# A change to a kernel

A Trainium2 kernel in raw Bass. Each change is traced through the code before it is run; then its result is given, and at the end why.

## The inputs

From the reference program:

~~~python
kernel_name = 'mk_cond_seq_d4_seqx_r4_b946c6'
~~~

The reference program's inputs, by name, type and shape:

~~~text
x: float32 [4, 512, 256]
cond_1024: float32 [4, 256]
L0_cond_norm1_w: float32 [256]
L0_cond_film1_w: float32 [256, 512]
L0_cond_film1_b: float32 [512]
L0_cond_q_w: float32 [256, 256]
L0_cond_q_b: float32 [256]
L0_cond_k_w: float32 [256, 256]
L0_cond_k_b: float32 [256]
L0_cond_v_w: float32 [256, 256]
L0_cond_v_b: float32 [256]
L0_cond_proj_w: float32 [256, 256]
L0_cond_proj_b: float32 [256]
L0_cond_norm2_w: float32 [256]
L0_cond_film2_w: float32 [256, 512]
L0_cond_film2_b: float32 [512]
L0_cond_mlp_w1: float32 [256, 1024]
L0_cond_mlp_b1: float32 [1024]
L0_cond_mlp_w2: float32 [1024, 256]
L0_cond_mlp_b2: float32 [256]
L1_cond_mat_qkv_w: float32 [768, 256]
L1_cond_q_bias: float32 [256]
L1_cond_v_bias: float32 [256]
L1_cond_scale_mul: float32 [1, 16, 1, 1]
L1_cond_proj_w: float32 [256, 256]
L1_cond_proj_b: float32 [256]
L1_cond_ada_w: float32 [1536, 256]
L1_cond_ada_b: float32 [1536]
L1_cond_fc1_w: float32 [1024, 256]
L1_cond_fc1_b: float32 [1024]
L1_cond_fc2_w: float32 [256, 1024]
L1_cond_fc2_b: float32 [256]
L2_cond_Wqkv: float32 [256, 768]
L2_cond_bqkv: float32 [768]
L2_cond_Wproj: float32 [256, 256]
L2_cond_bproj: float32 [256]
L2_cond_W1: float32 [256, 1024]
L2_cond_b1: float32 [1024]
L2_cond_W2: float32 [1024, 256]
L2_cond_b2: float32 [256]
L2_cond_Wt: float32 [256, 1536]
L2_cond_bt: float32 [1536]
L2_cond_g1: float32 [256]
L2_cond_be1: float32 [256]
L2_cond_g2: float32 [256]
L2_cond_be2: float32 [256]
L3_cond_ln_g: float32 [256]
L3_cond_ln_b: float32 [256]
L3_cond_Wg: float32 [256, 256]
L3_cond_bg: float32 [256]
L3_cond_Wb: float32 [256, 256]
L3_cond_bb: float32 [256]
L3_cond_Wqkv: float32 [768, 256]
L3_cond_bqkv: float32 [768]
L3_cond_Wp: float32 [256, 256]
L3_cond_bp: float32 [256]
L3_cond_W1: float32 [1024, 256]
L3_cond_b1: float32 [1024]
L3_cond_W2: float32 [256, 1024]
L3_cond_b2: float32 [256]
~~~

## The kernel

This version passes the check below. Parts that the changes do not touch are left out, as marked.

~~~python
from contextlib import ExitStack
import concourse.bass as bass
from concourse import mybir
F32 = mybir.dt.float32
F32R = mybir.dt.float32r
ALU = mybir.AluOpType
ACT = mybir.ActivationFunctionType
AX_X = mybir.AxisListType.X
LAYERS, BATCH, TOK, DIM, HID = 4, 4, 512, 256, 1024
HEADS, HD = 16, 16
P = 128
CH = DIM // P
TT = TOK // P
MT = HID // P
UNITS = HEADS // 4
JOBS = LAYERS * BATCH
TICKS = UNITS * TT
LEAD = 6
SHIFT_BACK = 4
RING = 7
PROBS = 12
BLK = 64
KS = BLK - 1
EPS = (1e-6, 1e-6, 1e-5, 1e-5)
SCALE = (DIM ** -0.5, 1.0, HD ** -0.5, 1.0)
C_Q, C_K, C_V, C_B1, C_MB, C_G, C_BE, N_COL = 0, 2, 4, 6, 14, 22, 26, 30
R_PB, R_FB, R_LB, POST_ROWS = 0, DIM, 2 * DIM, 3 * DIM
GATE_ROWS = 2 * DIM
LAYER_ROWS = POST_ROWS + GATE_ROWS
R_QK, R_SM, HEAD_ROWS = 0, 2 * DIM, 2 * DIM + HEADS
def layer(j):
    return j // BATCH
def batch(j):
    return j % BATCH
def multi(j):
    return layer(j) > 0
def bounded(j):
    return layer(j) == 1
def paired(kind, u):
    return layer(u // UNITS) == (1 if kind == "scores" else LAYERS - 1)
def direct(j):
    return layer(j) in (0, LAYERS - 1)
CODE = {"s": "scores", "m": "max", "a": "av", "t": "shift", "g": "gmax", "u": "shift1", "K": "stack", "C":
# ... lines 44 to 60 left out
    if kind in ("load_mod", "modrow", "mod"):
        return [(l, i) for l in layers for i in range(mod_rows(l))]
    if kind in ("load_w1", "load_qkv"):
# ... lines 64 to 69 left out
    if kind in ("scores0", "soft0", "pT0"):
        return [(j, t) for j in range(BATCH) for t in range(TT)]
    if kind in ("qktok", "qkss", "qknorm"):
        return [(j, t) for j in many[:BATCH] for t in range(TT)]
    if kind in ("qkroot", "qkrs", "gmax", "shift1"):
        return [(j, i) for j in many[:BATCH] for i in range({"gmax": 16, "shift1": 2}.get(kind, 1))]
    if kind in ("final", "store", "gatefix"):
# ... lines 77 to 81 left out
def mod_rows(l):
    return 2 if l < LAYERS - 1 else 1
TURNS = (
# ... lines 85 to 124 left out
def plan_steps():
    turn = {kind: iter(sequence(kind)) for kind in CODE.values()}
    plan = []
    for token in " ".join(TURNS).split():
        code = token.rstrip("0123456789")
        for _ in range(int(token[len(code):] or 1)):
            plan.append((CODE[code], *next(turn[CODE[code]])))
    return plan
PLAN = plan_steps()
RINGED = ("hT1", "v", "qktok", "q", "k", "max", "shift", "gmax", "shift1", "oT1", "oT2", "proj", "hT2", "fc1",
          "fc2a", "fc2", "gate", "modrow", "mod", "pT0", "fold", "scores", "scores0")
NTH, USE, USES = {}, {}, []
# ... lines 137 to 151 left out
PIECES = [s for s in PLAN if s[0].startswith("split")]
EARLY = [("split_qkv", 0, i) for i in range(3)] + [("split_wp", 0, 0)] + [("hT1", 0, i) for i in range(CH)]
WARM, WARM_Q = 12, 5
# ... lines 155 to 174 left out
def nth(kind, a, i=0):
    return NTH[(kind, a, i)]
def use(kind, a, i=0):
    return USE[(kind, a, i)] + 1
def cond_blocks_kernel(nc, x, cond, cols, rows, wqkv, wp, w1, w2, wmod, wgate, out):
    x_v = x.rearrange("b (t p) d -> p b t d", p=P)
    out_v = out.rearrange("b (t p) d -> p b t d", p=P)
    with ExitStack() as ctx:
        def sb(name, shape, dt=F32):
            return ctx.enter_context(nc.sbuf_tensor(name, shape, dt))
        def over(name, shape):
            return nc.alloc_sbuf_tensor_at(name, shape, F32, offset=nc.sbuf_base - 4 * shape[1] * shape[2])
        def rounded(name, shape, back):
            return nc.alloc_sbuf_tensor_at(name, shape, F32R, offset=nc.sbuf_base - back)
        def sem(name):
            return ctx.enter_context(nc.semaphore(name))
        X = sb("X", [P, BATCH * TT, DIM])
        unit = sb("unit", [P, P], F32R)
        ident = unit[:, :].bitcast(F32)
        colv = sb("colv", [P, LAYERS, N_COL])
        rowp = sb("rowp", [P, POST_ROWS])
        rowg = sb("rowg", [BATCH, GATE_ROWS])
        rowh = sb("rowh", [P, HEAD_ROWS])
        condT = sb("condT", [P, CH, BATCH])
        condS = sb("condS", [P, CH, BATCH])
        smrow = rowh[:, R_SM:R_SM + HEADS]
        raised = colv[0:64, 1, C_Q:C_Q + 1]
        of_head = colv[:, LAYERS - 1, C_B1:C_B1 + 4]
        wqkv_h = sb("wqkv_h", [P, CH, 3 * DIM], F32R)
        wqkv_l = sb("wqkv_l", [P, CH, 3 * DIM], F32R)
        wp_h = sb("wp_h", [P, CH, DIM], F32R)
        wp_l = sb("wp_l", [P, CH, DIM], F32R)
        w1_h = sb("w1_h", [P, CH, HID], F32R)
        w1_l = sb("w1_l", [P, CH, HID], F32R)
        w2_h = sb("w2_h", [P, MT, DIM], F32R)
        w2_l = sb("w2_l", [P, MT, DIM], F32R)
        wmod_s = sb("wmod_s", [P, CH, 2 * DIM])
        modr = sb("modr", [P, 4, BATCH])
        mods = sb("mods", [P, 2, 4, BATCH])
        modb = sb("modb", [P, 2, 4, BATCH])
        raw = sb("raw", [P, CH, DIM])
        gates = sb("gates", [P, 2, 2 * DIM])
        folded_l0 = rounded("folded_l0", [P, TT, DIM], 4 * TT * DIM)
        kbar = sb("kbar", [P, CH, TOK], F32R)
        tok1 = over("tok1", [P, TT, DIM])
        tok2 = sb("tok2", [P, TT, DIM])
        hT_h = sb("hT_h", [P, CH, TOK], F32R)
        hT_l = sb("hT_l", [P, CH, TOK], F32R)
        hT_f = over("hT_f", [P, CH, TOK])
        postT_h = sb("postT_h", [P, CH, TOK], F32R)
        postT_l = sb("postT_l", [P, CH, TOK], F32R)
        postT_f = over("postT_f", [P, CH, TOK])
        sq = sb("sq", [P, TOK])
        mrow = sq[0:BATCH, :]
        condE = sq[:, 0:CH * BATCH].rearrange("p (c b) -> p c b", c=CH)
        qh = sb("qh", [P, 2, TOK], F32R)
        ql = sb("ql", [P, 2, TOK], F32R)
        kh = sb("kh", [P, 2, TOK], F32R)
        kl = sb("kl", [P, 2, TOK], F32R)
        SQ = [sb(f"SQ{i}", [P, 2, TOK], F32R) for i in range(4)]
        SK = [sb(f"SK{i}", [P, 2, TOK], F32R) for i in range(4)]
        VW = HEADS * (HD + 1)
        V, folded_h = [], []
        for i in range(2):
            V.append(sb(f"V{i}", [P, TT, VW + 16]))
            folded_h.append(rounded(f"folded_h{i}", [P, TT, VW + 16], 4 * TT * (VW + 16)))
# ... lines 241 to 261 left out
        def folded_v(b):
            return folded_h[b % 2][:, :, 0:DIM], (folded_l1 if b % 2 else folded_l0)[:, :, :]
        nm0, nb0, sum0, rc0 = [small[:, n, :] for small in [sb("small", [P, 4, TT])] for n in range(4)]
        grow = nc.dram_tensor("gate_rows", (LAYERS - 1, BATCH, GATE_ROWS), F32, kind="Internal").ap()
        AVB = ctx.enter_context(nc.psum_tensor("AVB", [P, TOK], F32))
        rings = ctx.enter_context(nc.psum_tensor("rings", [P, RING * TOK], F32))
        ring = [rings[:, TOK * i:TOK * i + TOK] for i in range(RING)]
        def double(kind, a, i):
            first = USE[(kind, a, i - i % 2)]
            return paired(kind, a) and USE[(kind, a, i - i % 2 + 1)] == first + 1 and first % RING < RING - 1
        def two_banks(kind, a, i):
            first = USE[(kind, a, i)] % RING
            return rings[:, TOK * first:TOK * first + 2 * TOK].rearrange("p (n k) -> p n k", n=2)
        def bank(kind, a, i=0):
            return ring[USE[(kind, a, i)] % RING]
# ... lines 277 to 294 left out
        cond_in, cols_in, rows_in = sem("cond_in"), sem("cols_in"), sem("rows_in")
        raw_in, in_w2 = sem("raw_in"), sem("in_w2")
        in_mod = [sem(f"in_mod{i}") for i in range(2)]
        in_gate, in_rowp, in_rowg = sem("in_gate"), sem("in_rowp"), sem("in_rowg")
# ... lines 299 to 301 left out
        warm_ready = sem("warm_ready")
        cond_ready = sem("cond_ready")
        vb_ready = sem("vb_ready")
        e_ready = sem("e_ready")
# ... lines 306 to 308 left out
        gates_ready = sem("gates_ready")
        grow_out = sem("grow_out")
        gate_in = [sem(f"gate_in{i}") for i in range(2)]
        final_dve = sem("final_dve")
# ... lines 313 to 315 left out
        def STACK_IN(u):
            return 16 * 6 * ((u - UNITS * BATCH) // 4 + 1)
        def GATE_IN(j):
            return 16 * ((j - BATCH) // 2 + 1)
        def SHIFT_IN(u):
            return 16 * 2 * ((u - UNITS * BATCH) // 4 + 1)
        def slot_free(eng, u):
            if u - 4 >= UNITS * BATCH:
                eng.wait_ge(pe_ring, use("scores", u - 4, 4 * TT - 1))
        def unit_job(u):
            return u // UNITS
        def wcond(l):
            return condS if l in (1, 2) else condT
        parts_of = {"split_qkv": (wqkv_h, wqkv_l), "split_wp": (wp_h, wp_l), "split_w1": (w1_h, w1_l)}
        def part(which, kind, i):
            w = w2_h if kind == "split_w2" else parts_of[kind][0]
            if which:
                w = w2_l if kind == "split_w2" else parts_of[kind][1]
            return w[:, 2 * i:2 * i + 2, :] if kind == "split_w2" else w[:, :, DIM * i:DIM * (i + 1)]
        def piece(kind, a, i):
            n = PIECES.index((kind, a, i))
            if n < len(first_in):
                where = gT_f[:, n, :] if n < MT // 2 else probs[:, n, :]
                return where.rearrange("p (c n) -> p c n", c=CH)
            return raw[:, :, :]
        block = ctx.enter_context(nc.Block())
        @block.sync
        def _(sp):
            sp.dma_start(X[:, 0:TT, :], x_v[:, 0]).then_inc(x_in[0], 16)
            sp.dma_start(wmod_s[:, :, :], wmod[0, :, 0:2 * DIM].rearrange("(c p) n -> p c n", p=P)).then_inc(in_mod[0], 16)
            sp.dma_start(condT[:, :, :], cond.rearrange("(c p) b -> p c b", p=P)).then_inc(cond_in, 16)
            sp.dma_start(colv[:, :, :], cols).then_inc(cols_in, 16)
            for kind, a, i in PLAN:
                if (kind, a, i) == ("load_mod", 0, 0):
                    continue
                if kind in ("load_qkv", "load_wp", "load_w1", "load_w2"):
                    step = ("split" + kind[4:], a, i)
                    n = PIECES.index(step)
                    if n > len(first_in):
                        sp.wait_ge(done[PIECES[n - 1][0]], nth(*PIECES[n - 1]))
                    if kind == "load_w2":
                        src = w2[a, DIM * i:DIM * (i + 1), :]
                    else:
                        src = {"load_qkv": wqkv, "load_wp": wp, "load_w1": w1}[kind][a, :, DIM * i:DIM * (i + 1)]
                    got = raw_in if n >= len(first_in) else first_in[n]
                    sp.dma_start(piece(*step), src.rearrange("(c p) n -> p c n", p=P)).then_inc(got, 16)
                    if (kind, a, i) == ("load_qkv", 0, 2):
                        sp.dma_start(X[:, TT:2 * TT, :], x_v[:, 1]).then_inc(x_in[1], 16)
                    if (kind, a, i) == ("load_w1", 0, 3):
                        for b in range(2, BATCH):
                            sp.dma_start(X[:, b * TT:(b + 1) * TT, :], x_v[:, b]).then_inc(x_in[b], 16)
                        sp.dma_start(rowh[:, :], rows[LAYERS * LAYER_ROWS:].partition_broadcast(P)).then_inc(rows_in, 16)
                elif kind == "load_rows":
                    if a > 0:
                        sp.wait_ge(y2, nth("fc2", a * BATCH - 1, 1))
                    r = a * LAYER_ROWS
                    sp.dma_start(rowp[:, :], rows[r:r + POST_ROWS].partition_broadcast(P)).then_inc(in_rowp, 16)
                elif kind == "load_mod":
                    if a > 0 and i == 0:
                        sp.wait_ge(pe_ring, use("modrow", a - 1, mod_rows(a - 1) - 1 if a > 1 else 0))
                    elif a > 0:
                        sp.wait_ge(pe_ring, use("modrow", a, 0))
                    if (a, i) == (2, 0):
                        sp.wait_ge(pe_ring, use("gate", 1))
                    elif a == 3:
                        sp.wait_ge(pe_ring, use("gate", 2))
                    dst = qk[:, 0:2, :] if (a, i) == (0, 1) else wmod_s
                    src = wmod[a, :, 2 * DIM * i:2 * DIM * (i + 1)]
                    sp.dma_start(dst[:, :, :], src.rearrange("(c p) n -> p c n", p=P)).then_inc(in_mod[i], 16)
                elif kind == "load_gate":
                    sp.wait_ge(pe_ring, use("modrow", a, mod_rows(a) - 1))
                    if a > 1:
                        sp.wait_ge(grow_out, 16 * (a - 1))
                    sp.dma_start(wmod_s[:, :, :], wgate[a - 1].rearrange("(c p) n -> p c n", p=P)).then_inc(in_gate, 16)
                    r = a * LAYER_ROWS + POST_ROWS
                    sp.dma_start(rowg[:, :], rows[r:r + GATE_ROWS].partition_broadcast(BATCH)).then_inc(in_rowg, 16)
                elif kind == "gateout":
                    sp.wait_ge(done["gate"], nth("gate", a))
                    sp.dma_start(grow[a - 1], rowg[:, :]).then_inc(grow_out, 16)
                elif kind == "gatecast":
                    sp.wait_ge(grow_out, 16 * layer(a))
                    if a - 2 >= BATCH and layer(a - 2) < LAYERS - 1:
                        sp.wait_ge(done["fc2"], nth("fc2", a - 2, 1))
                    elif a - 2 >= BATCH:
                        sp.wait_ge(done["final"], nth("final", a - 2, TT - 1))
                    if a - 2 < BATCH:
                        sp.wait_ge(pe_ring, use("proj", 2, 1))
                    sp.dma_start(gates[:, a % 2, :], grow[layer(a) - 1, batch(a)].partition_broadcast(P)
                                 ).then_inc(gate_in[a % 2], 16)
                elif kind == "stack":
                    j, g = divmod(a, UNITS)
                    sp.wait_ge(done["k"], nth("k", j, 1))
                    sp.wait_ge(done["q"], nth("q", j, 1))
                    slot_free(sp, a)
                    sp.wait_ge(const_ready, 1)
                    for stack, parts in ((SQ[a % 4], (qh, ql, qh)), (SK[a % 4], (kh, kh, kl))):
                        for r, part in enumerate(parts):
                            src = part[2 * HD * g:2 * HD * g + 2 * HD, :, :]
                            sp.dma_start(stack[r:P:4, :, :].bitcast(F32), src.bitcast(F32)).then_inc(stacked[a % 4], 16)
                elif kind == "crow":
                    sp.wait_ge(done["shift1"], nth("shift1", unit_job(a), 1))
# ... lines 417 to 421 left out
                elif kind == "shift" and i == 1:
                    sp.wait_ge(done["shift"], nth("shift", a, i))
                    for par in range(2):
# ... lines 425 to 427 left out
                        s = cT[r:r + 8, :]
                        src = bass.AP(s.tensor, s.offset, [[P, 8], [P, 1], [1, P]]).bitcast(F32)
                        sp.dma_start(dst, s.bitcast(F32)).then_inc(shifted[a % 4], 16)
                elif kind == "store":
# ... lines 432 to 438 left out
        def _(pe):
            def claim(kind, a, i):
                n = USE[(kind, a, i)]
                if n >= RING:
                    k, b, m = USES[n - RING]
                    if k == "proj" and not direct(b):
                        pe.wait_ge(y1, nth(k, b, m) - 2 * BATCH)
                    else:
                        freed = {"hT1": hi_in["hT1"], "hT2": hi_in["hT2"], "fc2": y2, "scores0": exp0}.get(k, done.get(k))
                        if k == "fold":
                            k, b, m = ("split_qkv", 0, 2) if m == 0 else ("split_wp", 0, 0)
                            freed = done[k]
                        pe.wait_ge(freed, nth(k, b, m))
                return ring[n % RING]
            def product(out, stationary, moving, first, last):
                (sh, sl), (mh, ml) = stationary, moving
                pe.matmul(out, sh, mh, start=first, stop=False)
                pe.matmul(out, sh, ml, start=False, stop=False)
                return pe.matmul(out, sl, mh, start=False, stop=last)
            pe.wait_ge(warm_ready, 1)
            for _ in range(WARM):
                pe.matmul(ring[RING - 1][:, :], SK[0][:, 0, 0:P], SK[0][:, 0, :], start=True, stop=True)
            pe.wait_ge(const_ready, 1)
            for kind, a, i in PLAN:
                o = claim(kind, a, i) if kind in RINGED else None
                mm = None
                if (kind, a, i) == ("q", 0, 0):
                    for _ in range(WARM_Q):
                        pe.matmul(o[:, :], SK[0][:, 0, 0:P], SK[0][:, 0, :], start=True, stop=True)
                if kind in ("q", "k", "qktok", "v"):
                    pe.wait_ge(done["hT1"], nth("hT1", a, 0))
                    part = {"q": 0, "k": 1, "qktok": 1, "v": 2}[kind]
                    pe.wait_ge(done["split_qkv"], nth("split_qkv", layer(a), part))
                if kind == "modrow":
                    pe.wait_ge(in_mod[i], 16 * (a + 1))
                    pe.wait_ge(cond_ready, 1)
                    src = qk[:, 0:2, :] if (a, i) == (0, 1) else wmod_s
                    for c in range(CH):
                        mm = pe.matmul(o[0:BATCH, :], wcond(a)[:, c, :], src[:, c, :],
                                       start=(c == 0), stop=(c == CH - 1))
                elif kind == "mod":
                    pe.wait_ge(done["modrow"], nth("modrow", a, i))
                    for m in range(4):
                        mm = pe.transpose(o[:, BATCH * m:BATCH * (m + 1)], mrow[:, m * P:(m + 1) * P],
                                          ident[0:BATCH, 0:BATCH])
                elif kind == "gate":
                    pe.wait_ge(in_gate, 16 * a)
                    pe.wait_ge(cond_ready, 1)
                    for c in range(CH):
                        mm = pe.matmul(o[0:BATCH, :], wcond(a)[:, c, :], wmod_s[:, c, :],
                                       start=(c == 0), stop=(c == CH - 1))
                elif kind in ("hT1", "hT2"):
                    src = tok1 if kind == "hT1" else tok2
                    norm = "norm1" if kind == "hT1" else "norm2"
                    pe.wait_ge(done[norm], nth(norm, a))
                    for t in range(TT):
                        mm = pe.transpose(o[:, t * P:(t + 1) * P], src[:, t, i * P:(i + 1) * P], ident[:, :])
                elif kind == "v":
                    for t in range(2):
                        for c in range(CH):
                            if t == 0:
                                pe.wait_ge(done["hT1"], nth("hT1", a, c))
                            tok = (2 * i + t) * P
                            mm = product(o[:, t * DIM:(t + 1) * DIM], [h[:, c, tok:tok + P] for h in (hT_h, hT_l)],
                                         [w[:, c, 2 * DIM:3 * DIM] for w in (wqkv_h, wqkv_l)], c == 0, c == CH - 1)
                elif kind == "qktok":
                    for c in range(CH):
                        pe.wait_ge(done["hT1"], nth("hT1", a, c))
                        mm = product(o[:, :], [h[:, c, i * P:(i + 1) * P] for h in (hT_h, hT_l)],
                                     [w[:, c, 0:2 * DIM] for w in (wqkv_h, wqkv_l)], c == 0, c == CH - 1)
                elif kind in ("q", "k"):
                    off = DIM * (kind == "k") + i * P
                    if layer(a) == 1:
                        pe.wait_ge(done["qknorm"], nth("qknorm", a, TT - 1))
                        for t in range(TT):
                            mm = pe.transpose(o[:, t * P:(t + 1) * P], qk[:, t, off:off + P], ident[:, :])
                    else:
                        for c in range(CH):
# ... lines 517 to 550 left out
                elif kind == "av":
# ... lines 552 to 557 left out
                    for n in range(4):
                        pe.wait_ge(done["scores"], 4 * t + n + 1)
                        h = 4 * g + n
                        mm = pe.matmul(AVB[32 * n:32 * n + 32, :], V[j % 2][:, i, (HD + 1) * h:(HD + 1) * h + 32],
                                       probs[:, (4 * t + n) % PROBS, :],
                                       start=(i == 0), stop=(i == TT - 1))
                    mm.then_inc(pe_av, 1)
                    continue
                elif kind == "scores0":
# ... lines 567 to 600 left out
                elif kind == "oT2":
                    if a == JOBS - 1:
                        for t in range(2):
                            pe.wait_ge(done["oT1"], nth("oT1", a, 2 * i + t))
                            for c in range(CH):
                                mm = pe.transpose(o[:, DIM * c + t * P:DIM * c + (t + 1) * P],
                                                  tok2[:, 2 * i + t, c * P:(c + 1) * P], ident[:, :])
                        mm.then_inc(pe_ring, 1)
                        continue
                    pe.wait_ge(done["oT1"], nth("oT1", a, TT - 1))
# ... lines 611 to 629 left out
                elif kind in ("fc2a", "fc2"):
                    h = int(kind == "fc2")
                    for t in range(2):
                        tok = (2 * i + t) * P
                        for m in range(MT // 2):
# ... lines 635 to 637 left out
                            mm = product(o[:, t * DIM:(t + 1) * DIM], [x[:, m, tok:tok + P] for x in (gT_h, gT_l)],
                                         [w[:, h * MT // 2 + m, :] for w in (w2_h, w2_l)], m == 0, m == MT // 2 - 1)
                if mm is not None:
                    mm.then_inc(pe_ring, 1)
        @block.scalar
        def _(act):
            act.wait_ge(cond_in, 16)
            act.activation(condE[:, :, :], condT[:, :, :], ACT.Exp, scale=-1.0).then_inc(e_ready, 1)
            act.wait_ge(cols_in, 16)
            for kind, a, i in PLAN:
                if kind.startswith("split") and (kind, a, i) not in EARLY:
# ... lines 649 to 651 left out
                    if a > 0:
                        last = {"split_qkv": [("q", a * BATCH - 1, 1), ("k", a * BATCH - 1, 1), ("v", a * BATCH - 1, 1)][i % 3]
                                if a != 2 or i == 2 else ("qktok", a * BATCH - 1, TT - 1), "split_wp": ("proj", a * BATCH - 1, 1),
                                "split_w1": ("fc1", a * BATCH - 1, 2 * i + 1),
                                "split_w2": ("fc2a" if i < 2 else "fc2", a * BATCH - 1, 1)}[kind]
                        act.wait_ge(pe_ring, use(*last))
                    act.activation(part(0, kind, i), piece(kind, a, i), ACT.Copy).then_inc(w_hi, 1)
                elif kind == "headscale":
                    act.wait_ge(clip_ready, 1)
                    act.activation(smrow[:, :], smrow[:, :], ACT.Exp)
                    act.activation(raised, raised, ACT.Exp).then_inc(done[kind], 1)
                elif kind == "modrow":
                    act.wait_ge(pe_ring, use(kind, a, i))
                    if i > 0 or a > 0:
                        act.wait_ge(pe_ring, use("mod", a, 0) if i > 0 else use("mod", a - 1, mod_rows(a - 1) - 1))
                    act.activation(mrow[:, :], bank(kind, a, i)[0:BATCH, :], ACT.Copy
                                   ).then_inc(done[kind], 1)
                elif kind in ("hT1", "hT2"):
                    l, b, second = layer(a), batch(a), kind == "hT2"
                    act.wait_ge(pe_ring, use(kind, a, i))
                    act.wait_ge(done["mod"], nth("mod", l, min(int(second), mod_rows(l) - 1)))
                    n = 2 * second + i
                    if not second and a > 0 and i == 0:
                        act.wait_ge(pe_ring, use("v", a - 1, 1))
                    if second and i == 0 and POST_READ[(kind, a, i)]:
                        act.wait_ge(pe_ring, use(*POST_READ[(kind, a, i)]))
                    hi = postT_h if second else hT_h
                    full = postT_f if second else hT_f
# ... lines 680 to 683 left out
                elif kind == "v":
                    act.wait_ge(pe_ring, use(kind, a, i))
                    if i == 0 and a >= 2:
                        if multi(a - 2):
                            act.wait_ge(pe_av, nth("av", UNITS * (a - 1) - 1, TT - 1))
                        else:
                            act.wait_ge(pe_ring, use("proj", a - 2, 1))
                    src = bank(kind, a, i)
                    if multi(a):
                        if layer(a) in (1, LAYERS - 1) and batch(a) < 2 and i == 0:
# ... lines 694 to 699 left out
                    else:
                        act.activation(folded_v(a)[0][:, 2 * i:2 * i + 2, :],
                                       src[:, :].rearrange("p (t d) -> p t d", t=2), ACT.Copy).then_inc(hi_v0, 1)
                elif kind == "qkss":
                    t = nth(kind, a, i) - 1
# ... lines 705 to 707 left out
                    if (a, i) == (2 * BATCH - 1, 0):
                        act.wait_ge(pe_ring, use("mod", 2, 0))
                    act.activation(sq[:, :], qk[:, i, :], ACT.Square).then_inc(sq_ready, 1)
                elif kind == "qkroot":
                    act.wait_ge(ss_ready, nth(kind, a))
                    act.activation(rs[:, :, :], ss[:, :, :], ACT.Sqrt).then_inc(done[kind], 1)
                elif kind in ("q", "k"):
# ... lines 715 to 723 left out
                    if l == 1:
                        act.activation(hi[:, i, :], bank(kind, a, i)[:, :], ACT.Copy).then_inc(hi_qk[kind], 1)
                    else:
                        act.activation(hi[:, i, :], bank(kind, a, i)[:, :], ACT.Identity,
# ... lines 728 to 751 left out
                elif kind == "pT0":
# ... lines 753 to 755 left out
                    act.activation(pT_h[:, :, i * P:(i + 1) * P],
                                   bank(kind, a, i)[:, :].rearrange("p (k q) -> p k q", k=TT),
                                   ACT.Copy).then_inc(hi_in[kind], 1)
                elif kind == "av" and i == TT - 1:
                    act.wait_ge(pe_av, nth("av", a, i))
# ... lines 761 to 763 left out
                    if g == 0 and j == BATCH:
                        act.wait_ge(pe_ring, use("proj", j - 1, 1))
                    act.activation(oU[:, g, :], AVB[:, :], ACT.Copy).then_inc(unit_out, 1)
                elif kind == "oT2":
                    l = layer(a)
# ... lines 769 to 799 left out
                        ins.then_inc(done["fc1"], 1)
        @block.vector
        def _(dve):
            n_seq = [0]
            def link(ins):
                n_seq[0] += 1
                ins.then_inc(dve_seq, 1)
                dve.wait_ge(dve_seq, n_seq[0])
            nc.vector.memset(SK[0][:, :, :].bitcast(F32), 1.0).then_inc(warm_ready, 1)
            for i in range(1, 4):
                nc.vector.memset(SK[i][:, :, :].bitcast(F32), 1.0)
            nc.vector.memset(m16[:, :].bitcast(F32), 0.0)
            link(nc.vector.memset(mhalf[:, :], -0.5))
            dve.wait_ge(e_ready, 1)
            link(nc.vector.tensor_scalar(condE[:, :, :], condE[:, :, :], 1.0, None, ALU.add))
            link(nc.vector.reciprocal(condE[:, :, :], condE[:, :, :]))
            nc.vector.tensor_tensor(condS[:, :, :], condT[:, :, :], condE[:, :, :], ALU.mult).then_inc(cond_ready, 1)
            dve.wait_ge(cols_in, 16)
            dve.wait_ge(const_ready, 1)
            for c in range(CH):
                ins = nc.vector.tensor_scalar(vb[:, c, :], ident[:, :], 0.0, colv[:, 0, C_V + c:C_V + c + 1], ALU.mult, ALU.add)
            ins.then_inc(vb_ready, 1)
            for kind, a, i in PLAN:
                if kind == "headscale":
                    dve.wait_ge(const_ready, 1)
                    eighths = rcp[:, 0, 0:8]
                    link(nc.vector.tensor_reduce(eighths, ident[:, :].rearrange("p (n d) -> p n d", d=HD), AX_X, ALU.add))
                    link(nc.vector.tensor_tensor(of_head, eighths[:, 0:4], eighths[:, 4:8], ALU.add))
                    link(nc.vector.tensor_scalar(of_head, of_head, 0.25, None, ALU.mult))
                    nc.vector.tensor_scalar(colv[:, LAYERS - 1, C_V:C_V + 2], colv[:, LAYERS - 1, C_V:C_V + 2],
                                            DIM ** -0.5, None, ALU.mult)
                    dve.wait_ge(rows_in, 16)
                    nc.vector.tensor_scalar(raised, raised, LOG100, LOG_RAISE, ALU.min, ALU.add)
                    nc.vector.tensor_scalar(smrow[:, :], rowh[:, R_SM:R_SM + HEADS], LOG100, None, ALU.min
                                            ).then_inc(clip_ready, 1)
                elif kind == "mod":
                    l, q, n = a, a % 2, 2 * i
                    dve.wait_ge(pe_ring, use(kind, a, i))
                    if l >= 2:
                        dve.wait_ge(done["hT2"], nth("hT2", (l - 1) * BATCH - 1, CH - 1))
                    if nth(kind, a, i) > 1:
                        dve.wait_ge(done["mod"], nth(kind, a, i) - 1)
                    mb = colv[:, l, C_MB + 4 * i:C_MB + 4 * i + 4].unsqueeze(2).to_broadcast([P, 4, BATCH])
                    link(nc.vector.tensor_tensor(modr[:, :, :], bank(kind, a, i)[:, 0:4 * BATCH].rearrange(
                        "p (m b) -> p m b", b=BATCH), mb, ALU.add))
                    sc, sh = modr[:, 0:2, :], modr[:, 2:4, :]
                    g = colv[:, l, C_G + n:C_G + n + 2].unsqueeze(2).to_broadcast([P, 2, BATCH])
                    be = colv[:, l, C_BE + n:C_BE + n + 2].unsqueeze(2).to_broadcast([P, 2, BATCH])
                    if l < LAYERS - 1:
                        link(nc.vector.tensor_scalar(sc, sc, 1.0, None, ALU.add))
                    link(nc.vector.tensor_tensor(mods[:, q, n:n + 2, :], sc, g, ALU.mult))
                    link(nc.vector.tensor_tensor(sc, sc, be, ALU.mult))
                    nc.vector.tensor_tensor(modb[:, q, n:n + 2, :], sc, sh, ALU.add).then_inc(done["mod"], 1)
                elif (kind, a, i) in EARLY and kind == "hT1":
                    dve.wait_ge(hi_in[kind], nth(kind, a, i))
                    nc.vector.tensor_tensor(hT_l[:, i, :], hT_f[:, i, :], hT_h[:, i, :].bitcast(F32), ALU.subtract
                                            ).then_inc(done[kind], 1)
                elif kind == "split_wp" and a == 0:
                    dve.wait_ge(pe_ring, use("fold", 0, 1))
                    dve.wait_ge(in_rowp, 16)
                    nc.vector.tensor_tensor(rowp[:, R_PB:R_PB + DIM], bank("fold", 0, 1)[:, 0:DIM], rowp[:, R_PB:R_PB + DIM],
                                            ALU.add).then_inc(done[kind], 1)
                elif (kind, a, i) == ("split_qkv", 0, 2):
                    dve.wait_ge(pe_ring, use("fold", 0, 0))
# ... lines 864 to 870 left out
                    nc.vector.tensor_tensor(part(1, kind, i), piece(kind, a, i), part(0, kind, i).bitcast(F32), ALU.subtract
                                            ).then_inc(done[kind], 1)
                elif kind == "vones":
                    if layer(a) == 1:
                        dve.wait_ge(pe_ring, use("proj", a - 2, 1))
                        nc.vector.memset(V[a % 2][:, :, :], 1.0).then_inc(done[kind], 1)
                    else:
                        dve.wait_ge(pe_av, nth("av", UNITS * (a - 1) - 1, TT - 1))
                        sums = V[a % 2][:, :, 0:VW].rearrange("p t (h e) -> p t h e", e=HD + 1)[:, :, :, HD:HD + 1]
                        nc.vector.memset(sums, DIM ** 0.5).then_inc(done[kind], 1)
                elif kind == "gate":
                    dve.wait_ge(pe_ring, use(kind, a))
                    dve.wait_ge(in_rowg, 16 * a)
                    nc.vector.tensor_tensor(rowg[:, :], bank(kind, a)[0:BATCH, :], rowg[:, :], ALU.add
                                            ).then_inc(done["gate"], 1)
                elif kind in ("stat1", "stat2") and not (kind == "stat2" and a == JOBS - 1):
                    w = int(kind == "stat2")
                    l, b = layer(a), batch(a)
                    if w:
                        dve.wait_ge(done["proj"], nth("proj", a, 1))
                    elif l == 0:
                        dve.wait_ge(x_in[b], 16)
                    else:
                        dve.wait_ge(done["fc2"], nth("fc2", a - BATCH, 1))
                    if nth(kind, a) > 1:
                        dve.wait_ge(rstd2 if w else rstd1, nth(kind, a) - 1)
# ... lines 897 to 903 left out
                    if l == 0:
                        link(ins)
                        link(nc.vector.tensor_tensor(var[:, w, :], mv[:, w, :, 0], mv[:, w, :, 0], ALU.mult))
                        ins = nc.vector.tensor_tensor(var[:, w, :], var[:, w, :], mv[:, w, :, 1], ALU.add)
                    ins.then_inc(done[kind], 1)
                elif kind == "oT2":
# ... lines 910 to 951 left out
                elif kind == "final" and a == JOBS - 1:
# ... lines 953 to 957 left out
                    nc.vector.scalar_tensor_tensor(out=tok2[:, i, :], in0=tok2[:, i, :], scalar=rstd[:, 1, i:i + 1],
                                                   in1=tmp[:, i, :], op0=ALU.mult, op1=ALU.add).then_inc(final_dve, 1)
                elif kind == "qktok":
                    dve.wait_ge(pe_ring, use(kind, a, i))
# ... lines 962 to 965 left out
                    nc.vector.tensor_tensor(qk[:, i, :], bank(kind, a, i)[:, :], rowh[:, R_QK:R_QK + TOK],
                                            ALU.add).then_inc(done[kind], 1)
                elif kind == "qkss":
                    t = nth(kind, a, i) - 1
# ... lines 970 to 972 left out
                    nc.vector.tensor_reduce(ss[:, i, :], sq[:, :].rearrange("p (h d) -> p h d", d=HD),
                                            AX_X, ALU.add).then_inc(done[kind], 1)
                elif kind == "qkroot":
                    dve.wait_ge(done["qkss"], nth("qkss", a, TT - 1))
# ... lines 977 to 984 left out
                elif kind == "qknorm":
                    dve.wait_ge(done["qkrs"], nth("qkrs", a))
                    r = rs[:, i, :].unsqueeze(2).to_broadcast([P, 2 * HEADS, HD])
                    v = qk[:, i, :].rearrange("p (h d) -> p h d", d=HD)
                    nc.vector.tensor_tensor(v, v, r, ALU.mult).then_inc(done[kind], 1)
                elif kind in ("q", "k"):
                    l = layer(a)
# ... lines 992 to 994 left out
                    if l == 1:
                        nc.vector.tensor_tensor(lo[:, i, :], bank(kind, a, i)[:, :], hi[:, i, :].bitcast(F32),
                                                ALU.subtract).then_inc(done[kind] if kind == "q" else k_lo, 1)
                        if kind == "k":
# ... lines 999 to 1004 left out
                            nc.vector.tensor_tensor(kbar[:, i, :].rearrange("p (n k) -> p n k", n=4),
                                                    total.unsqueeze(1).to_broadcast([P, 4, P]),
                                                    of_head.unsqueeze(2).to_broadcast([P, 4, P]), ALU.mult).then_inc(kbar_ready, 1)
                    else:
                        nc.vector.scalar_tensor_tensor(out=lo[:, i, :], in0=bank(kind, a, i)[:, :],
                                                       scalar=colv[:, l, col:col + 1], in1=hi[:, i, :].bitcast(F32),
                                                       op0=ALU.add, op1=ALU.subtract).then_inc(done[kind], 1)
                elif kind == "gmax":
                    half, chunk, c = i % 2, i // 2 % 2, i // 4
# ... lines 1014 to 1068 left out
                elif kind == "soft0":
                    dve.wait_ge(exp0, nth(kind, a, i))
                    link(nc.vector.reciprocal(rc0[:, i:i + 1], sum0[:, i:i + 1]))
                    nc.vector.tensor_scalar(probs[:, i, :], probs[:, i, :], rc0[:, i:i + 1], None,
                                            ALU.mult).then_inc(done["soft0"], 1)
                elif kind == "oT1":
                    dve.wait_ge(pe_ring, use(kind, a, i))
# ... lines 1076 to 1107 left out
                elif kind in ("proj", "fc2a", "fc2"):
# ... lines 1109 to 1116 left out
                    if kind == "fc2":
                        dve.wait_ge(done["fc2a"], nth("fc2a", a, i))
                        nc.vector.tensor_tensor(dst, src, dst, ALU.add).then_inc(y2, 1)
                    else:
                        nc.vector.tensor_tensor(dst, src, rowp[:, off:off + DIM].unsqueeze(1).to_broadcast([P, 2, DIM]),
                                                ALU.add).then_inc(y1 if kind == "proj" else done["fc2a"], 1)
        @block.gpsimd
        def _(pool):
            n_seq = [0]
            def link(ins):
                n_seq[0] += 1
                ins.then_inc(pool_seq, 1)
                pool.wait_ge(pool_seq, n_seq[0])
# ... lines 1130 to 1135 left out
            for kind, a, i in PLAN:
# ... lines 1137 to 1169 left out
                elif kind == "fc2" or kind == "proj" and not direct(a):
# ... lines 1171 to 1182 left out
                    else:
                        pool.wait_ge(done["norm2"], nth("norm2", a))
                    nc.gpsimd.tensor_tensor(xs, xs, y, ALU.add).then_inc(done[kind], 1)
                elif kind == "gatefix":
                    pool.wait_ge(gate_in[a % 2], GATE_IN(a))
# ... lines 1188 to 1193 left out
                    nc.gpsimd.tensor_tensor(gm, gm, rowp[:, R_FB:R_FB + DIM], ALU.mult)
                    nc.gpsimd.tensor_tensor(bt, bt, sq[:, 0:DIM], ALU.add).then_inc(gates_ready, 1)
                elif kind == "bias":
                    pool.wait_ge(done["norm1"], nth("norm1", a))
# ... lines 1198 to 1212 left out
                elif kind == "final" and a < JOBS - 1:
# ... lines 1214 to 1218 left out
                    link(nc.gpsimd.tensor_tensor(t, t, gates[:, a % 2, DIM:2 * DIM], ALU.add))
                    nc.gpsimd.tensor_tensor(t, t, X[:, TT * b + i, :], ALU.add).then_inc(done["final"], 1)
LOG100 = 4.605170185988092
LOG_RAISE = -0.328504066972036
def kernel(**inputs):
# ... lines 1224 to 1228 left out
    def regroup(w):
        return w.reshape(HEADS, HD, 3, -1).transpose(2, 0, 1, 3).reshape(3 * DIM, -1)
    def parts(w, order):
        return np.concatenate([w[..., DIM * n:DIM * (n + 1)] for n in order], axis=-1)
    def by_unit(w, blocks):
        out = [w[..., DIM * n:DIM * (n + 1)] for n in range(w.shape[-1] // DIM)]
        for n in range(blocks):
            v = out[n].reshape(-1, UNITS, 2, 2, HD).transpose(0, 2, 1, 3, 4)
            out[n] = v.reshape(w.shape[:-1] + (DIM,))
        return np.concatenate(out, axis=-1)
# ... lines 1239 to 1256 left out
    bqkv = [np.concatenate([g["L0_cond_q_b"], g["L0_cond_k_b"], g["L0_cond_v_b"]]),
            np.concatenate([np.tile(np.repeat(g["L1_cond_scale_mul"].reshape(UNITS, 2, 2).transpose(0, 2, 1), TT), 4),
# ... lines 1259 to 1269 left out
    rows = np.concatenate([v for l in range(LAYERS) for v in (pb[l], fb[l], lb[l], gb[l])] + [
        by_unit(g["L1_cond_q_bias"], 1), zero,
        g["L1_cond_scale_mul"].reshape(UNITS, 2, 2).transpose(1, 0, 2).reshape(-1)])
# ... lines 1273 to 1276 left out
    for name, a in host.items():
        a = np.ascontiguousarray(a)
        arrays[f"in_{name}"] = a
        args.append(nc.dram_tensor(f"in_{name}", a.shape, mybir.dt.from_np(a.dtype), kind="ExternalInput").ap())
    out = nc.dram_tensor("out", (BATCH, TOK, DIM), F32, kind="ExternalOutput").ap()
# ... lines 1282 to 1285 left out
~~~

## The check

Each version is built for the chip and then run in the instruction-level simulator with its race detector on. The run must end, and the outputs must be finite and agree with the reference within bounds. A version can fail by a data race, a semaphore race, a deadlock, NaN or inf, wrong values, a read of memory that it has not written, or a refusal by the build. The simulator fills memory that was never written with NaN and refuses most reads of bytes that still belong to an earlier tile.

## Change 1, to the kernel above

~~~diff
--- before.py
+++ after.py
@@ -193,7 +193,7 @@
         ident = unit[:, :].bitcast(F32)
         colv = sb("colv", [P, LAYERS, N_COL])
         rowp = sb("rowp", [P, POST_ROWS])
-        rowg = sb("rowg", [BATCH, GATE_ROWS])
+        rowg = sb("rowg", [P, P])
         rowh = sb("rowh", [P, HEAD_ROWS])
         condT = sb("condT", [P, CH, BATCH])
         condS = sb("condS", [P, CH, BATCH])
@@ -225,7 +225,7 @@
         postT_l = sb("postT_l", [P, CH, TOK], F32R)
         postT_f = over("postT_f", [P, CH, TOK])
         sq = sb("sq", [P, TOK])
-        mrow = sq[0:BATCH, :]
+        mrow = sq[:, 0:P]
         condE = sq[:, 0:CH * BATCH].rearrange("p (c b) -> p c b", c=CH)
         qh = sb("qh", [P, 2, TOK], F32R)
         ql = sb("ql", [P, 2, TOK], F32R)
@@ -341,9 +341,9 @@
         block = ctx.enter_context(nc.Block())
         @block.sync
         def _(sp):
+            sp.dma_start(condT[:, :, :], cond.rearrange("(c p) b -> p c b", p=P)).then_inc(cond_in, 16)
             sp.dma_start(X[:, 0:TT, :], x_v[:, 0]).then_inc(x_in[0], 16)
             sp.dma_start(wmod_s[:, :, :], wmod[0, :, 0:2 * DIM].rearrange("(c p) n -> p c n", p=P)).then_inc(in_mod[0], 16)
-            sp.dma_start(condT[:, :, :], cond.rearrange("(c p) b -> p c b", p=P)).then_inc(cond_in, 16)
             sp.dma_start(colv[:, :, :], cols).then_inc(cols_in, 16)
             for kind, a, i in PLAN:
                 if (kind, a, i) == ("load_mod", 0, 0):
@@ -385,15 +385,18 @@
                 elif kind == "load_gate":
                     sp.wait_ge(pe_ring, use("modrow", a, mod_rows(a) - 1))
                     if a > 1:
-                        sp.wait_ge(grow_out, 16 * (a - 1))
+                        sp.wait_ge(grow_out, 16 * 4 * (a - 1))
                     sp.dma_start(wmod_s[:, :, :], wgate[a - 1].rearrange("(c p) n -> p c n", p=P)).then_inc(in_gate, 16)
                     r = a * LAYER_ROWS + POST_ROWS
-                    sp.dma_start(rowg[:, :], rows[r:r + GATE_ROWS].partition_broadcast(BATCH)).then_inc(in_rowg, 16)
+                    for n in range(4):
+                        sp.dma_start(rowg[32 * n:32 * n + BATCH, :], rows[r + P * n:r + P * (n + 1)].partition_broadcast(BATCH)
+                                     ).then_inc(in_rowg, 16)
                 elif kind == "gateout":
                     sp.wait_ge(done["gate"], nth("gate", a))
-                    sp.dma_start(grow[a - 1], rowg[:, :]).then_inc(grow_out, 16)
+                    for n in range(4):
+                        sp.dma_start(grow[a - 1, :, P * n:P * (n + 1)], rowg[32 * n:32 * n + BATCH, :]).then_inc(grow_out, 16)
                 elif kind == "gatecast":
-                    sp.wait_ge(grow_out, 16 * layer(a))
+                    sp.wait_ge(grow_out, 16 * 4 * layer(a))
                     if a - 2 >= BATCH and layer(a - 2) < LAYERS - 1:
                         sp.wait_ge(done["fc2"], nth("fc2", a - 2, 1))
                     elif a - 2 >= BATCH:
@@ -450,6 +453,12 @@
                             freed = done[k]
                         pe.wait_ge(freed, nth(k, b, m))
                 return ring[n % RING]
+            def row_by_quarters(out, stationary, moving):
+                for c in range(CH):
+                    for n in range(4):
+                        ins = pe.matmul(out[32 * n:32 * n + BATCH, 0:P], stationary[:, c, :], moving[:, c, n * P:(n + 1) * P],
+                                        start=(c == 0), stop=(c == CH - 1))
+                return ins
             def product(out, stationary, moving, first, last):
                 (sh, sl), (mh, ml) = stationary, moving
                 pe.matmul(out, sh, mh, start=first, stop=False)
@@ -473,20 +482,14 @@
                     pe.wait_ge(in_mod[i], 16 * (a + 1))
                     pe.wait_ge(cond_ready, 1)
                     src = qk[:, 0:2, :] if (a, i) == (0, 1) else wmod_s
-                    for c in range(CH):
-                        mm = pe.matmul(o[0:BATCH, :], wcond(a)[:, c, :], src[:, c, :],
-                                       start=(c == 0), stop=(c == CH - 1))
+                    mm = row_by_quarters(o, wcond(a), src)
                 elif kind == "mod":
                     pe.wait_ge(done["modrow"], nth("modrow", a, i))
-                    for m in range(4):
-                        mm = pe.transpose(o[:, BATCH * m:BATCH * (m + 1)], mrow[:, m * P:(m + 1) * P],
-                                          ident[0:BATCH, 0:BATCH])
+                    mm = pe.transpose(o[:, 0:P], mrow[:, :], ident[:, :])
                 elif kind == "gate":
                     pe.wait_ge(in_gate, 16 * a)
                     pe.wait_ge(cond_ready, 1)
-                    for c in range(CH):
-                        mm = pe.matmul(o[0:BATCH, :], wcond(a)[:, c, :], wmod_s[:, c, :],
-                                       start=(c == 0), stop=(c == CH - 1))
+                    mm = row_by_quarters(o, wcond(a), wmod_s)
                 elif kind in ("hT1", "hT2"):
                     src = tok1 if kind == "hT1" else tok2
                     norm = "norm1" if kind == "hT1" else "norm2"
@@ -664,7 +667,7 @@
                     act.wait_ge(pe_ring, use(kind, a, i))
                     if i > 0 or a > 0:
                         act.wait_ge(pe_ring, use("mod", a, 0) if i > 0 else use("mod", a - 1, mod_rows(a - 1) - 1))
-                    act.activation(mrow[:, :], bank(kind, a, i)[0:BATCH, :], ACT.Copy
+                    act.activation(mrow[:, :], bank(kind, a, i)[:, 0:P], ACT.Copy
                                    ).then_inc(done[kind], 1)
                 elif kind in ("hT1", "hT2"):
                     l, b, second = layer(a), batch(a), kind == "hT2"
@@ -840,8 +843,8 @@
                     if nth(kind, a, i) > 1:
                         dve.wait_ge(done["mod"], nth(kind, a, i) - 1)
                     mb = colv[:, l, C_MB + 4 * i:C_MB + 4 * i + 4].unsqueeze(2).to_broadcast([P, 4, BATCH])
-                    link(nc.vector.tensor_tensor(modr[:, :, :], bank(kind, a, i)[:, 0:4 * BATCH].rearrange(
-                        "p (m b) -> p m b", b=BATCH), mb, ALU.add))
+                    link(nc.vector.tensor_tensor(modr[:, :, :], bank(kind, a, i)[:, 0:P].rearrange(
+                        "p (m x) -> p m x", x=32)[:, :, 0:BATCH], mb, ALU.add))
                     sc, sh = modr[:, 0:2, :], modr[:, 2:4, :]
                     g = colv[:, l, C_G + n:C_G + n + 2].unsqueeze(2).to_broadcast([P, 2, BATCH])
                     be = colv[:, l, C_BE + n:C_BE + n + 2].unsqueeze(2).to_broadcast([P, 2, BATCH])
@@ -880,8 +883,8 @@
                         nc.vector.memset(sums, DIM ** 0.5).then_inc(done[kind], 1)
                 elif kind == "gate":
                     dve.wait_ge(pe_ring, use(kind, a))
-                    dve.wait_ge(in_rowg, 16 * a)
-                    nc.vector.tensor_tensor(rowg[:, :], bank(kind, a)[0:BATCH, :], rowg[:, :], ALU.add
+                    dve.wait_ge(in_rowg, 16 * 4 * a)
+                    nc.vector.tensor_tensor(rowg[:, :], bank(kind, a)[:, 0:P], rowg[:, :], ALU.add
                                             ).then_inc(done["gate"], 1)
                 elif kind in ("stat1", "stat2") and not (kind == "stat2" and a == JOBS - 1):
                     w = int(kind == "stat2")
~~~

### Trace

1. The diff, hunk by hunk.
   - `rowg` changes from [4, 512] to [128, 128].
   - `mrow` changes from `sq[0:BATCH, :]` to `sq[:, 0:P]`.
   - The `condT` DMA moves to the front of the sync queue.
   - `load_gate` fills `rowg` by four DMAs at partitions 32n..32n+3. `gateout` stores by four DMAs. The waits on `grow_out` use 64 per layer.
   - A helper `row_by_quarters` is added on PE. It writes PSUM partitions 32n..32n+3, columns 0:128.
   - `modrow` and `gate` on PE use the helper. `mod` becomes one 128x128 transpose.
   - ACT `modrow` copies `bank(...)[:, 0:P]` into `mrow[:, :]`, 128 partitions.
   - DVE `mod` reads columns 32m+b of the bank.
   - DVE `gate` waits `in_rowg` at 64a and adds 128 partitions of the bank and of `rowg`.

2. Space. `rowg` took 512*4 = 2048 bytes per partition and now takes 512. The total shrinks by 1536 bytes. The aliases built from `nc.sbuf_base` are relative to the tensor just before them, so they shift along with it. Nothing is exceeded.

3. The moved DMA. Does anything depend on `condT` being third? ACT waits `cond_in` at 16, and `x_in[0]`, `in_mod[0]` and `cols_in` are separate semaphores. Each still gets one increment of 16 from its own DMA. The move is harmless.

4. Semaphore counts.
   - `load_gate(1)` adds 4*16 = 64 to `in_rowg`, and DVE waits `16 * 4 * 1` = 64. Layer 2 reaches 128 and layer 3 reaches 192, matching `16 * 4 * a`.
   - `gateout` adds 64 per layer. `load_gate(2)` waits 64 and `load_gate(3)` waits 128. `gatecast` waits 64*layer, which is 64, 128 or 192.
   - Can increments of layer 2 meet the wait of layer 1? The layer 2 `rowg` DMAs are issued after `grow_out` is at 64. That needs `done["gate"]` of layer 1, which comes after the DVE wait at 64. Each wait is the full sum of everything issued so far, so no mixture satisfies it early.

5. The matmuls. For c=0, n=0..3 the outputs are `out[0:4]`, `out[32:36]`, `out[64:68]` and `out[96:100]`, each [4, 128] in fp32. Stationary is [128, 4] and moving is [128, 128]. Output start partitions 0/32/64/96 are legal column tiles. Does the start of n=1 destroy the group of n=0? The Trainium skill's PSUM page says the zero region is the bank times the quadrants the matmul writes, and that groups in different quadrants of one bank are independent. The c=1 pass therefore accumulates properly in each quadrant. All use the same row tile, so the rule about different row tiles does not apply.

6. Values. Partition 32n+b, column p holds row b, element 128n+p. The transpose puts it at partition p, column 32n+b. DVE takes `[:, 0:P]` as m by 32 and slices `0:BATCH`, which gives [p, m, b]. That is the former `BATCH*m + b` layout. For m=3, b=3 this is column 99, taken from partition 99. The indices agree. The `gate` store, with n=2, sends `rowg[64:68]` to columns 256:384 of `grow[a-1]`, and this is right too.

7. Overlap on `sq`. `mrow` now covers partitions 4..127 as well. `condE` is `sq[:, 0:8]` and DVE's last read of it precedes `cond_ready`. PE `modrow` waits for that semaphore, and ACT then waits `pe_ring` before writing `sq`. Closed for the first row. The other printed users, ACT `Square` into `sq[:, :]` and the pool read of `sq[:, 0:DIM]`, span all partitions. They already overlapped the old region at partitions 0..3, so their ordering against `modrow` covers the new rows as well. The `Square` at `(a, i) == (2 * BATCH - 1, 0)` also waits `use("mod", 2, 0)`.

8. Who writes the rest of the bank that ACT now reads? `bank("modrow", 0, 0)[:, 0:P]` has 128 partitions. PE wrote 0..3, 32..35, 64..67 and 96..99, which is 16 rows. The other 112 rows must come from an earlier user of that bank. The printed warm-up writes only `ring[RING - 1]`, bank 6. `WARM_Q` writes the bank of `q(0,0)`, and q waits for `done["hT1"]`, whose ACT part waits for `done["mod"]` and so comes after this `modrow`. The sequence `TURNS` is left out, so the exact bank number is unseen. What can precede `modrow(0,0)` on PE is limited to steps that need no modulation, such as a few `hT1` transposes and folds. Reuse of a ring bank would need n >= 7, and `hT1` banks are freed only by `hi_in["hT1"]`, which is after mod. The bank is therefore very likely at its first use, and if it is not bank 6 those 112 rows were never written.

9. What follows from that read? ACT copies never-written PSUM, which the simulator holds as NaN, into `sq`. `pe.transpose(o[:, 0:P], mrow[:, :], ident[:, :])` then takes all 128 partitions as the contraction axis. If the transpose multiplies by identity, NaN times 0 spoils the useful columns too. If it only moves data, NaN lands in columns that DVE skips. The read itself happens either way.

10. Does the same occur in `rowg`? The DMAs write `rowg[32 * n:32 * n + BATCH, :]`, 16 partitions. DVE `gate` reads `rowg[:, :]`, 128 partitions. The diff adds no memset of `rowg`, and in the previous version it had only four partitions, so no unchanged line is likely to fill the new ones. At `gate(1)` the add reads `rowg[4:32, :]` and its counterparts with nothing written there. This does not depend on the ring order, since `rowg` is its own tensor. The result goes back to unused rows, and `gateout` stores only the good ones.

11. Weighing. Counts, layout, PSUM flags and overlaps hold. The faults are the full-width reads with no initialisation: first the ACT `modrow` copy of a bank with 16 written rows, then, certain whatever the bank is, the DVE add on `rowg`. Both are reads of never-written memory at the point of access. A NaN in the output would be only their consequence. The forecast is a stop on such a read, most likely at the first `modrow` copy. The chief doubt is whether NaN in unused lanes is tolerated.

Verdict before the run: it reads memory that it has not written, or goes out of bounds (chance of passing: 13 in 100).

### Result

The version read memory that it had not written, or went out of bounds.

~~~text
RuntimeError: Attempt to read data for psum tensor rings (id: 2) accessed memory that's partially uninitialized
~~~

## Trying a fix

Steps 8 to 10 found this fault. The message names psum tensor `rings`, "partially uninitialized", which fits the ACT `modrow` copy of 128 rows where `row_by_quarters` wrote 16. A repair must supply every row that is read, in the bank and in `rowg`, whose 112 unfilled rows are the same slip.

~~~diff
--- before.py
+++ after.py
@@ -455,4 +455,5 @@
                 return ring[n % RING]
             def row_by_quarters(out, stationary, moving):
+                pe.transpose(out[:, 0:P], ident[:, :], ident[:, :])
                 for c in range(CH):
                     for n in range(4):
@@ -813,4 +814,5 @@
                 nc.vector.memset(SK[i][:, :, :].bitcast(F32), 1.0)
             nc.vector.memset(m16[:, :].bitcast(F32), 0.0)
+            nc.vector.memset(rowg[:, :], 0.0)
             link(nc.vector.memset(mhalf[:, :], -0.5))
             dve.wait_ge(e_ready, 1)
~~~

The transpose of `ident` writes finite values into all 128 rows before the quarter matmuls overwrite theirs with `start` at c=0, so ACT, the later transpose and the DVE add read written data. The `rowg` memset precedes `cond_ready`, which PE awaits before the `modrow` that releases `load_gate`. No count or space changes. The risks are a left-out user of `sq` that races with the wider `mrow`, and the new PE write before the group; both look small. Chance of passing: 82 in 100.

The patched version passed the check.

The pass confirms that written rows in `rings` and `rowg` end the stop. It does not show whether either hunk would pass alone, nor was the patched version run on a chip. The patch cures the fault and gives up no part of the change, but `row_by_quarters` now issues one more PE instruction per call, also where the bank already holds written rows. For `rowg`, four DVE adds on the filled rows would do instead of the memset.

## Why change 1 failed

For the ACT and DVE reads here, the check allows a read to cover only written bytes, whether or not the result of a row is used later; the check's text and the message show this. Before the change, ACT copied `bank(kind, a, i)[0:BATCH, :]`, exactly the rows of the matmul, and `rowg` had only the partitions that its DMA filled.

On a chip the failing version's spare rows would hold the bank's old contents. They land in columns that `[:, :, 0:BATCH]` skips. The Trainium skill's TensorE page describes the transpose as `in.T @ identity`. Finite leftovers then do no harm, but whether a stale NaN or inf would spread into the used columns is not settled.

The trace in hindsight. The forecast before the first run was right. Step 8 decided it, though its bank number rested in part on the left-out `TURNS`. The last sentence of step 4 is not shown for `gatecast`: with `TURNS` left out, a `gateout` of a later layer may already be issued when `gatecast` waits for its own layer's count. The wait is safe all the same, because `load_gate(a)` first waits for the full count of the earlier layers and `gateout(a)` comes after it, so the later increments are ordered after those that the wait counts. Step 7's list of the other printed users of `sq` is incomplete: it leaves out the DVE `tensor_reduce` for `qkss`, which reads `sq[:, :]`. That read also spans all partitions, so the step's argument covers it too. Step 9 left open how the transpose treats NaN, and no run answers it. The result settles the doubt of step 11 for `rings`: a read of unused, unwritten rows is not tolerated. The second fault, in step 10, is not what the message names, and the run most likely stopped before it. The patched version removes it with `nc.vector.memset(rowg[:, :], 0.0)`, so no run shows it by itself.

To carry over. When a narrow matmul result is spread over quadrants and then read at full width, count the partitions each matmul writes (the stationary operand's columns) against the partitions the reader names, and do the same for any SBUF tensor that is widened with it. Where ACT or DVE is the reader, as here, every row in the difference must have been written earlier in that tensor, or be left out of the read.
